# A change to a kernel

A Trainium2 kernel in raw Bass. Each change is traced through the code before it is run; then its result is given, and at the end why.

## The kernel

This version passes the check below.

~~~python
import concourse.bass as bass
from concourse import mybir
from contextlib import ExitStack
F32 = mybir.dt.float32
I32 = mybir.dt.int32
I16 = mybir.dt.int16
F16 = mybir.dt.float16
BF16 = mybir.dt.bfloat16
ALU = mybir.AluOpType
ACT = mybir.ActivationFunctionType
AX = mybir.AxisListType
PE_ENGINE = mybir.EngineType.PE
DVE_ENGINE = mybir.EngineType.DVE
def gnn_layer(nc, x, src, dst, edge, eps, W1, b1, gamma1, beta1, W2, b2, gamma2, beta2, out, h_rows, tables):
    P = 128
    N, D = x.shape
    E = src.shape[0]
    F = W1.shape[1]
    FC = F // P
    NBLK = -(-N // P)
    NREST = N - (NBLK - 1) * P
    NT = -(-E // P)
    TREST = E - (NT - 1) * P
    NCH = -(-NT // P)
    NTP = NCH * P
    CROW = NT - 1 - (NCH - 1) * P
    PAD = 30000
    SETS, ST, GT = 6, 6, 16
    CT = SETS * ST
    T = CT + GT
    NSTEP = (NT - 1) // T
    TAILG = NT - NSTEP * T - CT
    assert NSTEP % 2 == 0 and 0 < TAILG <= GT
    WT = 7
    WS = 30
    WG = 76
    COVER = 21
    AB = 3
    AR = -(-NBLK // AB)
    RING = 3
    WC = SETS * WS
    NBASE = SETS + 1
    K = 16
    NG = NT // K
    TT = NT - NG * K
    NACC = max(N + 100, NBLK * P)
    Q = 512
    NQ = -(-N // Q)
    LN_EPS = 1e-5
    ctx = ExitStack()
    with ctx:
        def sb(name, shape, dt=F32):
            return ctx.enter_context(nc.sbuf_tensor(name, shape, dt))
        def sem(name):
            return ctx.enter_context(nc.semaphore(name))
        sizes = [RING * ST * D, 2 * GT * D, 2 * GT * D, 2 * NBLK * WC // 2, 2 * ST * AB * AR * WT // 2]
        at = [sum(sizes[:i]) for i in range(len(sizes) + 1)]
        stage = sb("stage", [P, at[-1]])
        e_cnt = stage[:, at[0]:at[1]].rearrange("p (r k d) -> p r k d", r=RING, k=ST)
        e_gat = stage[:, at[1]:at[2]].rearrange("p (b k d) -> p b k d", b=2, k=GT)
        g_gat = stage[:, at[2]:at[3]].rearrange("p (b k d) -> p b k d", b=2, k=GT)
        cnt = stage[:, at[3]:at[4]].bitcast(F16).rearrange("p (b a w) -> p b a w", b=2, a=NBLK)
        zhot = stage[:, at[4]:at[5]].bitcast(F16).rearrange("p (b k w) -> p b k w", b=2, k=ST)
        BD = NBLK * D
        xs = stage[:, 0:BD].rearrange("p (i d) -> p i d", d=D)
        hs = stage[:, BD:2 * BD].rearrange("p (i d) -> p i d", d=D)
        left = stage[:, 2 * BD:3 * BD].rearrange("p (i d) -> p i d", d=D)
        stats = stage[:, 3 * BD:3 * BD + 6 * NBLK].rearrange("p (i s) -> p i s", s=6)
        row0 = stage[:, 3 * BD + 6 * NBLK:3 * BD + 6 * NBLK + P]
        LN = 3 * BD + 6 * NBLK + P
        mv = stage[:, LN:LN + 2 * NBLK].rearrange("p (i s) -> p i s", s=2)
        rstd = stage[:, LN + 2 * NBLK:LN + 3 * NBLK]
        nmr = stage[:, LN + 3 * NBLK:LN + 4 * NBLK]
        y1 = stage[:, 0:FC * NQ * Q].rearrange("p (c n) -> p c n", c=FC)
        hback = stage[:, FC * NQ * Q:FC * NQ * Q + BD].rearrange("p (i d) -> p i d", d=D)
        AFTER = FC * NQ * Q + BD
        w1s = stage[:, AFTER:AFTER + F]
        w2s = stage[:, AFTER + F:AFTER + F + FC * D].rearrange("p (c d) -> p c d", c=FC)
        bstat = stage[:, AFTER + 2 * F:AFTER + 2 * F + FC * NQ * 6].rearrange("p (c q s) -> p c q s", c=FC, q=NQ)
        ebuf = stage[:, at[1]:at[1] + K * D].rearrange("p (k d) -> p k d", k=K)
        gbuf = stage[:, at[2]:at[2] + K * D].rearrange("p (k d) -> p k d", k=K)
        onehot = stage[:, at[3]:at[3] + K * P].rearrange("p (k w) -> p k w", k=K)
        rel_w = stage[:, at[4]:at[4] + K]
        acc = sb("acc", [P, 2, NACC])
        accf = acc[:, :, :].rearrange("p a n -> p (a n)")
        raw_i = accf[:, 0:4 * NTP].bitcast(I32).rearrange("p (a c e) -> p a c e", a=4, c=NCH)
        raw_f = accf[:, NTP:4 * NTP].rearrange("p (a c e) -> p a c e", a=3, c=NCH)
        idxT = accf[:, 4 * NTP:7 * NTP].rearrange("p (a t) -> p a t", a=3)
        tmp = [accf[:, j * NTP:(j + 1) * NTP] for j in range(3)]
        y2 = acc[:, 1, :]
        otile = acc[:, 0, 0:NBLK * P].rearrange("p (i d) -> p i d", d=D)
        hp = sb("hp", [P, 3, NBLK, D], BF16)
        xback = hp[:, :, :, :].rearrange("p a i d -> p (a i d)").bitcast(F32)[:, 0:BD].rearrange("p (i d) -> p i d", d=D)
        sd = hp[:, :, :, :].rearrange("p a i d -> p (a i d)").bitcast(F32)[:, 0:2 * NTP].rearrange("p (a t) -> p a t", a=2)
        key = sb("key", [P, NTP], F16)
        row = sb("row", [P, NTP], BF16)
        rel = sb("rel", [P, NTP], BF16)
        gat_src = sb("gat_src", [P, NSTEP + 1, GT], I16)
        gat_flat = gat_src[:, :, :].rearrange("p i g -> p (i g)")
        off_i = sb("off_i", [P, NTP], I32)
        base_i = sb("base_i", [P, (NSTEP + 1) * NBASE], I32)
        idx_ring = sb("idx_ring", [P, 2, GT], I32)
        rhot = sb("rhot", [P, 2, ST, P], BF16)
        dhot = sb("dhot", [P, 2, T, WT])
        dhot_b = sb("dhot_b", [P, 2, T, WT], BF16)
        e_last = sb("e_last", [P, D])
        zk = sb("zk", [P, AB * AR * WT], F16)
        iota_b = sb("iota_b", [P, P], BF16)
        ident = sb("ident", [P, P])
        ones = sb("ones", [P, P])
        ones_b = sb("ones_b", [P, P], BF16)
        zero_b = sb("zero_b", [P, P], BF16)
        wbase = sb("wbase", [P, NBLK])
        eps_c = sb("eps_c", [P, 1])
        viol = sb("viol", [P, 8])
        flag = sb("flag", [P, 1], I32)
        prm = sb("prm", [P, 9])
        epsb = sb("epsb", [P, 1])
        bmv = sb("bmv", [P, FC, 2])
        bsc = sb("bsc", [P, FC, 3])
        ps = ctx.enter_context(nc.psum_tensor("ps", [P, 8, Q], F32))
        bank = [ps[:, i, :] for i in range(8)]
        set_ps = [[bank[AB * b + j][:, 0:AR * WS].rearrange("p (a w) -> p a w", a=AR) for j in range(AB)] for b in range(2)]
        ed = bank[6].rearrange("p (a n) -> p a n", a=2)
        prod = bank[7][:, 0:WC]
        psf = ps[:, :, :].rearrange("p b n -> p (b n)")
        x_in, idx_in, prm_in = sem("x_in"), sem("idx_in"), sem("prm_in")
        c_fill, const_ok, pads = sem("c_fill"), sem("const_ok"), sem("pads")
        ln_stats, ln_scale, h_done = sem("ln_stats"), sem("ln_scale"), sem("h_done")
        act_sq, h_out, split_done = sem("act_sq"), sem("h_out"), sem("split_done")
        idx_float, idx_bank, idx_taken = sem("idx_float"), sem("idx_bank"), sem("idx_taken")
        firsts, viol_ok, viol_sum = sem("firsts"), sem("viol_ok"), sem("viol_sum")
        tables_ok, tables_out, tables_in = sem("tables_ok"), sem("tables_out"), sem("tables_in")
        setup_done, last_edges = sem("setup_done"), sem("last_edges")
        chain = sem("chain")
        passed = {n: sem("passed_" + n) for n in ("sync", "gpsimd", "tensor", "vector")}
        set_free = sem("set_free")
        hot_ready = sem("hot_ready")
        cnt_ready = sem("cnt_ready")
        ring_free = sem("ring_free")
        cnt_landed = [sem(f"cnt_landed{r}") for r in range(RING)]
        step_summed = sem("step_summed")
        dhot_ready = sem("dhot_ready")
        idx_ready = sem("idx_ready")
        gat_e = [sem(f"gat_e{b}") for b in range(2)]
        gat_h = [sem(f"gat_h{b}") for b in range(2)]
        gat_ready = sem("gat_ready")
        prod_done = sem("prod_done")
        prod_taken = sem("prod_taken")
        ed_taken = sem("ed_taken")
        acc_add = sem("acc_add")
        sums_done = sem("sums_done")
        sl = {n: sem("slow_" + n) for n in ("loaded", "gathered", "idx", "onehot", "mm", "added", "tail", "step")}
        back_in, zT, z_ready = sem("back_in"), sem("zT"), sem("z_ready")
        mm1, y_out, y_stat = sem("mm1"), sem("y_out"), sem("y_stat")
        bn_stat, bn_coef, y_norm = sem("bn_stat"), sem("bn_coef"), sem("y_norm")
        mm2, y2_out, o_T, o_ready, stored = sem("mm2"), sem("y2_out"), sem("o_T"), sem("o_ready"), sem("stored")
        block = ctx.enter_context(nc.Block())
        TPB = Q // P
        HB = [list(range(i, min(i + TPB, NBLK))) for i in range(0, NBLK, TPB)]
        IB = [(a, list(range(i, min(i + TPB, NCH)))) for a in range(3) for i in range(0, NCH, TPB)]
        def steps(eng, body):
            for i in range(2):
                body(i, 0, i, "first" if i == 0 else "whole")
            with eng.Fori(1, NSTEP // 2) as u:
                for b in range(2):
                    body(u * 2 + b, u, b, "whole")
            body(NSTEP, NSTEP // 2, 0, "last")
        @block.sync
        def _(sp):
            sp.wait_ge(pads, 2)
            for a, v in enumerate((src, dst)):
                full = (NCH - 1) * P * P
                sp.dma_start(raw_i[:, a, 0:NCH - 1, :], v[0:full].rearrange("(c p e) -> p c e", p=P, e=P)).then_inc(idx_in, 16)
                sp.dma_start(raw_i[0:CROW, a, NCH - 1, :], v[full:full + CROW * P].rearrange("(p e) -> p e", e=P)).then_inc(idx_in, 16)
                sp.dma_start(raw_i[CROW:CROW + 1, a, NCH - 1, 0:TREST], v[E - TREST:E].rearrange("(p e) -> p e", p=1)).then_inc(idx_in, 16)
            sp.dma_start(xs[:, 0:NBLK - 1, :], x[0:(NBLK - 1) * P, :].rearrange("(i p) d -> p i d", p=P)).then_inc(x_in, 16)
            sp.dma_start(xs[0:NREST, NBLK - 1, :], x[(NBLK - 1) * P:N, :]).then_inc(x_in, 16)
            sp.dma_start(e_last[0:TREST, :], edge[E - TREST:E, :]).then_inc(last_edges, 16)
            with nc.allow_non_contiguous_dma(reason="short parameter vectors"):
                for j, v in enumerate((b1, gamma1, beta1)):
                    sp.dma_start(prm[:, FC * j:FC * j + FC], v.rearrange("(c p) -> p c", p=P)).then_inc(prm_in, 16)
                for j, v in enumerate((b2, gamma2, beta2)):
                    sp.dma_start(prm[:, 3 * FC + j:3 * FC + j + 1], v.rearrange("(p c) -> p c", c=1)).then_inc(prm_in, 16)
                sp.dma_start(epsb[:, :], eps.rearrange("(p c) -> p c", c=1).to_broadcast([P, 1])).then_inc(prm_in, 16)
            sp.wait_ge(h_done, 1)
            sp.dma_start(h_rows[0:(NBLK - 1) * P, :].rearrange("(i p) d -> p i d", p=P), hs[:, 0:NBLK - 1, :]).then_inc(h_out, 16)
            sp.dma_start(h_rows[(NBLK - 1) * P:N, :], hs[0:NREST, NBLK - 1, :]).then_inc(h_out, 16)
            sp.wait_ge(tables_ok, 1)
            sp.dma_start(tables, accf[:, 4 * NTP:6 * NTP]).then_inc(tables_out, 16)
            sp.wait_ge(h_out, 32)
            sp.wait_ge(setup_done, 1)
            slow = sp.value_load(flag[0:1, 0:1], min_val=0, max_val=8 * E)
            with sp.If(slow < 1):
                def load_step(i, u, b, kind):
                    sp.wait_ge(step_summed, i + 1)
                    sp.sem_inc(passed["sync"], 1)
                    lo = i * (T * P) + CT * P
                    if kind == "last":
                        sp.dma_start(e_gat[:, b, 0:TAILG - 1, :], edge[lo:lo + (TAILG - 1) * P, :].rearrange("(k p) d -> p k d", p=P)).then_inc(gat_e[b], 16)
                    else:
                        for h in range(2):
                            n = GT // 2
                            sp.dma_start(e_gat[:, b, h * n:(h + 1) * n, :],
                                         edge[bass.ds(lo + h * n * P, n * P), :].rearrange("(k p) d -> p k d", p=P)).then_inc(gat_e[b], 16)
                    for s in range(SETS):
                        r = (SETS * b + s) % RING
                        sp.wait_ge(ring_free, i * SETS + s + 1)
                        sp.sem_inc(passed["sync"], 1)
                        sp.dma_start(e_cnt[:, r], edge[bass.ds(i * (T * P) + s * ST * P, ST * P), :].rearrange("(k p) d -> p k d", p=P)).then_inc(cnt_landed[r], 16)
                steps(sp, load_step)
            with sp.Else():
                sp.dma_start(sd.rearrange("p a t -> p (a t)"), tables).then_inc(tables_in, 16)
                with sp.Fori(0, NG) as g:
                    sp.wait_ge(sl["added"], g * NBLK + 1)
                    sp.sem_inc(passed["sync"], 1)
                    for h in range(2):
                        n = K // 2
                        sp.dma_start(ebuf[:, h * n:(h + 1) * n, :],
                                     edge[bass.ds(g * (K * P) + h * n * P, n * P), :].rearrange("(k p) d -> p k d", p=P)).then_inc(sl["loaded"], 16)
                sp.wait_ge(sl["added"], NG * NBLK + 2)
                lo = NG * K * P
                sp.dma_start(ebuf[:, 0:TT - 1, :], edge[lo:lo + (TT - 1) * P, :].rearrange("(k p) d -> p k d", p=P)).then_inc(sl["loaded"], 16)
                sp.dma_start(ebuf[0:TREST, TT - 1, :], edge[E - TREST:E, :]).then_inc(sl["loaded"], 16)
            sp.wait_ge(sums_done, 1)
            for v, buf in ((h_rows, hback), (x, xback)):
                sp.dma_start(buf[:, 0:NBLK - 1, :], v[0:(NBLK - 1) * P, :].rearrange("(i p) d -> p i d", p=P)).then_inc(back_in, 16)
                sp.dma_start(buf[0:NREST, NBLK - 1, :], v[(NBLK - 1) * P:N, :]).then_inc(back_in, 16)
            sp.dma_start(w1s, W1).then_inc(back_in, 16)
            sp.dma_start(w2s, W2.rearrange("(c p) d -> p c d", p=P)).then_inc(back_in, 16)
            n_out = 0
            for i, blks in enumerate(HB):
                sp.wait_ge(o_ready, i + 1)
                lo, n = blks[0], len(blks)
                if blks[-1] == NBLK - 1:
                    n -= 1
                    sp.dma_start(out[(NBLK - 1) * P:N, :], otile[0:NREST, NBLK - 1, :]).then_inc(stored, 16)
                    n_out += 1
                if n:
                    sp.dma_start(out[lo * P:(lo + n) * P, :].rearrange("(i p) d -> p i d", p=P), otile[:, lo:lo + n, :]).then_inc(stored, 16)
                    n_out += 1
            sp.wait_ge(stored, 16 * n_out)
        @block.gpsimd
        def _(gp):
            def iota_to(t, pattern):
                nc.gpsimd.iota(t, pattern, base=0, channel_multiplier=0, allow_small_or_imprecise_dtypes=True).then_inc(const_ok, 1)
            nc.gpsimd.memset(ones[:, :], 1.0).then_inc(c_fill, 1)
            nc.gpsimd.memset(ones_b[:, :], 1.0)
            nc.gpsimd.memset(zero_b[:, :], 0.0)
            iota_to(zk[:, :], [[1, AB * AR * WT]])
            iota_to(iota_b[:, :], [[1, P]])
            iota_to(wbase[:, :], [[P, NBLK]])
            gp.wait_ge(c_fill, 1)
            nc.gpsimd.affine_select(out=ident[:, :], in_=ones[:, :], compare_op=ALU.is_equal, fill=0.0, base=0,
                                    pattern=[[-1, P]], channel_multiplier=1).then_inc(const_ok, 1)
            nc.gpsimd.affine_select(out=row0, in_=ones[:, :], compare_op=ALU.is_equal, fill=0.0, base=0,
                                    pattern=[[0, P]], channel_multiplier=1).then_inc(const_ok, 1)
            gp.wait_ge(h_out, 32)
            gp.wait_ge(setup_done, 1)
            def gathers(buf, b, tiles, landed):
                for k in range(tiles):
                    gp.indirect_dma_start(buf[:, k, :], None, h_rows[:, :],
                                          bass.IndirectOffsetOnAxis(ap=idx_ring[:, b, k:k + 1], axis=0)).then_inc(landed, 16)
            slow = gp.value_load(flag[0:1, 0:1], min_val=0, max_val=8 * E)
            with gp.If(slow < 1):
                def gather_step(i, u, b, kind):
                    gp.wait_ge(idx_ready, i + 1)
                    gp.sem_inc(passed["gpsimd"], 1)
                    gathers(g_gat[:, b], b, TAILG if kind == "last" else GT, gat_h[b])
                steps(gp, gather_step)
            with gp.Else():
                with gp.Fori(0, NG) as g:
                    gp.wait_ge(sl["idx"], g + 1)
                    gp.sem_inc(passed["gpsimd"], 1)
                    gathers(gbuf, 0, K, sl["gathered"])
                gp.wait_ge(sl["idx"], NG + 1)
                gathers(gbuf, 0, TT, sl["gathered"])
        @block.scalar
        def _(ac):
            ac.wait_ge(ln_stats, 1)
            nc.scalar.activation(rstd, mv[:, :, 1], ACT.Sqrt, bias=eps_c[:, :], scale=1.0).then_inc(act_sq, 1)
            ac.wait_ge(ln_scale, 1)
            for i in range(NBLK):
                last = nc.scalar.activation(hs[:, i, :], xs[:, i, :], ACT.Relu, bias=nmr[:, i:i + 1], scale=rstd[:, i:i + 1])
            last.then_inc(h_done, 1)
            ac.wait_ge(h_done, 1)
            nc.scalar.activation(hp[:, 0], hs[:, :, :], ACT.Copy).then_inc(split_done, 1)
            ac.wait_ge(split_done, 2)
            nc.scalar.activation(hp[:, 1], left[:, :, :], ACT.Copy).then_inc(split_done, 1)
            ac.wait_ge(split_done, 4)
            nc.scalar.activation(hp[:, 2], left[:, :, :], ACT.Copy).then_inc(split_done, 1)
            ac.wait_ge(setup_done, 1)
            slow = ac.value_load(flag[0:1, 0:1], min_val=0, max_val=8 * E)
            with ac.If(slow < 1):
                def count_step(i, u, b, kind):
                    ac.wait_ge(prod_done, i + 1)
                    for s in range(SETS):
                        ac.wait_ge(set_free, i * SETS + s + 3)
                        for j in range(AB):
                            n = min(AR, NBLK - j * AR)
                            last = nc.scalar.activation(cnt[:, b, j * AR:j * AR + n, s * WS:(s + 1) * WS],
                                                        set_ps[s % 2][j][:, 0:n, :], ACT.Copy)
                        last.then_inc(cnt_ready, 1)
                steps(ac, count_step)
            t = 0
            for q in range(NQ):
                for c in range(FC):
                    n = min(Q, N - q * Q)
                    ac.wait_ge(mm1, t + 1)
                    nc.scalar.activation(y1[:, c, q * Q:q * Q + n], bank[4 + t % 4][:, 0:n], ACT.Identity,
                                         bias=prm[:, c:c + 1], scale=1.0).then_inc(y_out, 1)
                    t += 1
            ac.wait_ge(bn_stat, 1)
            nc.scalar.activation(bsc[:, :, 2], bmv[:, :, 1], ACT.Sqrt, bias=eps_c[:, :], scale=1.0).then_inc(act_sq, 1)
            ac.wait_ge(bn_coef, 1)
            for q in range(NQ):
                for c in range(FC):
                    n = min(Q, N - q * Q)
                    nc.scalar.activation(y1[:, c, q * Q:q * Q + n], y1[:, c, q * Q:q * Q + n], ACT.Relu,
                                         bias=bsc[:, c, 1:2], scale=bsc[:, c, 0:1]).then_inc(y_norm, 1)
            ac.wait_ge(bn_stat, 2)
            nc.scalar.activation(bsc[:, 0:1, 2], bmv[:, 0:1, 1], ACT.Sqrt, bias=eps_c[:, :], scale=1.0).then_inc(act_sq, 1)
            ac.wait_ge(bn_coef, 2)
            for q in range(NQ):
                n = min(Q, N - q * Q)
                nc.scalar.activation(y2[:, q * Q:q * Q + n], y2[:, q * Q:q * Q + n], ACT.Relu,
                                     bias=bsc[:, 0, 1:2], scale=bsc[:, 0, 0:1]).then_inc(y_norm, 1)
        @block.vector
        def _(ve):
            n_chain = [0]
            def link(ins):
                n_chain[0] += 1
                ins.then_inc(chain, 1)
                ve.wait_ge(chain, n_chain[0])
            nc.vector.memset(xs[:, NBLK - 1, :], 0.0)
            nc.vector.memset(e_last[:, :], 0.0).then_inc(pads, 1)
            nc.vector.memset(raw_i[:, 0, NCH - 1, :], 0)
            nc.vector.memset(raw_i[:, 1, NCH - 1, :], PAD).then_inc(pads, 1)
            nc.vector.memset(eps_c[:, :], LN_EPS)
            ve.wait_ge(idx_in, 96)
            nc.vector.tensor_scalar(raw_i[:, 2], raw_i[:, 0], 7, None, ALU.logical_shift_right)
            link(nc.vector.tensor_scalar(raw_i[:, 3], raw_i[:, 0], P - 1, None, ALU.bitwise_and))
            nc.vector.tensor_copy(raw_f[:, :], raw_i[:, 1:4]).then_inc(idx_float, 1)
            ve.wait_ge(x_in, 32)
            for i in range(NBLK):
                last = nc.vector.bn_stats(stats[:, i, :], xs[:, i, :])
            link(last)
            for i in range(NBLK):
                last = nc.vector.bn_aggr(mv[:, i, :], stats[:, i, :])
            last.then_inc(ln_stats, 1)
            ve.wait_ge(act_sq, 1)
            link(nc.vector.reciprocal(rstd, rstd))
            nc.vector.scalar_tensor_tensor(out=nmr, in0=mv[:, :, 0], scalar=-1.0, in1=rstd,
                                           op0=ALU.mult, op1=ALU.mult).then_inc(ln_scale, 1)
            for n, (a, cs) in enumerate(IB):
                ve.wait_ge(idx_bank, n + 1)
                w = len(cs) * P
                last = nc.vector.tensor_copy(idxT[:, a, cs[0] * P:cs[0] * P + w], bank[4 + n % 4][:, 0:w])
                last.then_inc(idx_taken, 1)
            ve.wait_ge(firsts, 1)
            bt, relf, chk = tmp
            link(nc.vector.tensor_copy(bt, psf[:, 0:NTP]))
            link(nc.vector.tensor_tensor(relf, idxT[:, 0], bt, ALU.subtract))
            nc.vector.tensor_copy(rel[:, :], relf)
            nc.vector.tensor_copy(row[:, :], idxT[:, 2])
            nc.vector.scalar_tensor_tensor(out=key[:, :], in0=idxT[:, 1], scalar=float(WT), in1=relf, op0=ALU.mult, op1=ALU.add)
            link(nc.vector.scalar_tensor_tensor(out=idxT[:, 1], in0=idxT[:, 1], scalar=float(P), in1=idxT[:, 2], op0=ALU.mult, op1=ALU.add))
            nc.vector.tensor_copy(gat_src[:, :, :], idxT[:, 1, 0:(NSTEP + 1) * T].rearrange("p (i t) -> p i t", t=T)[:, :, CT:T]).then_inc(tables_ok, 1)
            chk1 = chk[:, 0:NT]
            link(nc.vector.tensor_scalar(chk1, relf[:, 0:NT], float(WT), None, ALU.is_ge))
            link(nc.vector.scalar_tensor_tensor(out=chk1, in0=relf[:, 0:NT], scalar=PAD / 2.0, in1=chk1, op0=ALU.is_lt, op1=ALU.mult))
            link(nc.vector.scalar_tensor_tensor(out=chk1, in0=relf[:, 0:NT], scalar=0.0, in1=chk1, op0=ALU.is_lt, op1=ALU.add))
            link(nc.vector.tensor_reduce(viol[:, 0:1], chk1, axis=AX.X, op=ALU.add))
            TI = (NSTEP + 1) * T
            btv = bt[:, 0:TI].rearrange("p (i t) -> p i t", t=T)
            offv = relf[:, 0:TI].rearrange("p (i t) -> p i t", t=T)
            chkv = chk[:, 0:TI].rearrange("p (i t) -> p i t", t=T)
            for s in range(SETS):
                nc.vector.tensor_tensor(offv[:, :, s * ST:(s + 1) * ST], btv[:, :, s * ST:(s + 1) * ST],
                                        btv[:, :, s * ST:s * ST + 1].to_broadcast([P, NSTEP + 1, ST]), ALU.subtract)
            link(nc.vector.tensor_tensor(offv[:, :, CT:T], btv[:, :, CT:T], btv[:, :, CT:CT + 1].to_broadcast([P, NSTEP + 1, GT]), ALU.subtract))
            nc.vector.tensor_copy(base_i[:, :].rearrange("p (i s) -> p i s", s=NBASE), btv[:, :, 0:CT + 1:ST])
            nc.vector.tensor_copy(off_i[:, 0:TI], relf[:, 0:TI])
            link(nc.vector.tensor_scalar(chkv[:, :, 0:CT], offv[:, :, 0:CT], float(WS - WT), None, ALU.is_gt))
            link(nc.vector.tensor_reduce(viol[:, 1:2], chkv[:, :, 0:CT], axis=AX.XY, op=ALU.add))
            link(nc.vector.memset(chk, 0.0))
            link(nc.vector.tensor_scalar(chkv[:, 0:NSTEP, CT:T], offv[:, 0:NSTEP, CT:T], float(WG - WT), None, ALU.is_gt))
            link(nc.vector.tensor_scalar(chkv[:, NSTEP:NSTEP + 1, CT:CT + TAILG], offv[:, NSTEP:NSTEP + 1, CT:CT + TAILG], float(WG - WT), None, ALU.is_gt))
            link(nc.vector.tensor_reduce(viol[:, 2:3], chk, axis=AX.X, op=ALU.add))
            link(nc.vector.tensor_scalar(chk[:, 0:NT], relf[:, 0:NT], 0.0, None, ALU.is_lt))
            link(nc.vector.tensor_reduce(viol[:, 3:4], chk[:, 0:NT], axis=AX.X, op=ALU.add))
            link(nc.vector.memset(chk, 0.0))
            for s in range(SETS):
                link(nc.vector.tensor_tensor(chkv[:, :, s * ST + 1:(s + 1) * ST], offv[:, :, s * ST + 1:(s + 1) * ST],
                                             offv[:, :, s * ST:(s + 1) * ST - 1], ALU.subtract))
            link(nc.vector.tensor_scalar(chk, chk, float(WT), None, ALU.is_gt))
            link(nc.vector.tensor_reduce(viol[:, 4:5], chk, axis=AX.X, op=ALU.add))
            lastv = offv[:, :, ST - 1:CT:ST]
            link(nc.vector.tensor_scalar(chkv[:, :, 0:SETS], lastv, float(COVER - WT), None, ALU.is_lt))
            link(nc.vector.tensor_reduce(viol[:, 5:6], chkv[:, :, 0:SETS], axis=AX.XY, op=ALU.add))
            nc.vector.tensor_reduce(viol[:, 6:7], viol[:, 0:6], axis=AX.X, op=ALU.add).then_inc(viol_ok, 1)
            ve.wait_ge(split_done, 1)
            nc.vector.tensor_tensor(left[:, :, :], hs[:, :, :], hp[:, 0], ALU.subtract).then_inc(split_done, 1)
            ve.wait_ge(split_done, 3)
            nc.vector.tensor_tensor(left[:, :, :], left[:, :, :], hp[:, 1], ALU.subtract).then_inc(split_done, 1)
            ve.wait_ge(tables_out, 16)
            link(nc.vector.memset(acc[:, :, :], 0.0))
            ve.wait_ge(viol_sum, 1)
            link(nc.vector.tensor_copy(flag[:, :], bank[4][:, 0:1]))
            ve.wait_ge(const_ok, 5)
            ve.wait_ge(split_done, 5)
            ve.sem_inc(setup_done, 1)
            slow = ve.value_load(flag[0:1, 0:1], min_val=0, max_val=8 * E)
            with ve.If(slow < 1):
                for s_, credit in ((set_free, 2), (cnt_ready, 2), (ring_free, RING), (step_summed, 2), (prod_done, 2),
                                   (prod_taken, 1), (ed_taken, 1), (acc_add, 1)):
                    ve.sem_inc(s_, credit)
                nc.vector.tensor_copy(idx_ring[:, 0, :], gat_src[:, 0, :]).then_inc(idx_ready, 1)
                ADDS = NBASE + SETS
                def bases(i, n):
                    return nc.values_load_multi_w_load_instructions(base_i[0:1, bass.ds(i * NBASE, n)], engines=(DVE_ENGINE,),
                                                                    min_val=0, max_val=N - 1)[1]
                def add_edges(i):
                    base = bases(i, NBASE)
                    ve.wait_ge(step_summed, i + 3)
                    for s in range(NBASE):
                        w = WS if s < SETS else WG
                        a = acc[:, :, bass.ds(base[s], w)]
                        ve.wait_ge(acc_add, i * ADDS + s + 1)
                        nc.vector.tensor_tensor(a, a, ed[:, :, s * WS:s * WS + w], ALU.add).then_inc(acc_add, 1)
                    ve.wait_ge(acc_add, i * ADDS + NBASE + 1)
                    nc.vector.memset(ed[:, :, 0:SETS * WS + WG], 0.0).then_inc(ed_taken, 1)
                def add_products(i):
                    base = bases(i, SETS)
                    ve.wait_ge(prod_done, i + 3)
                    for s in range(SETS):
                        a = acc[:, 0, bass.ds(base[s], WS)]
                        ve.wait_ge(acc_add, i * ADDS + NBASE + s + 1)
                        nc.vector.tensor_tensor(a, a, prod[:, s * WS:(s + 1) * WS], ALU.add).then_inc(acc_add, 1)
                    ve.wait_ge(acc_add, i * ADDS + ADDS + 1)
                    nc.vector.memset(prod, 0.0).then_inc(prod_taken, 1)
                def hots(i, s):
                    ve.wait_ge(set_free, i * SETS + s + 1)
                    for k in range(ST):
                        t = i * T + (s * ST + k)
                        nc.vector.tensor_scalar(zhot[:, s % 2, k, :], zk[:, :], key[:, bass.ds(t, 1)], None, ALU.is_equal)
                        last = nc.vector.tensor_scalar(rhot[:, s % 2, k, :], iota_b[:, :], row[:, bass.ds(t, 1)], None, ALU.is_equal)
                    last.then_inc(hot_ready, 1)
                def one_step(i, u, b, kind):
                    g = TAILG if kind == "last" else GT
                    ve.wait_ge(step_summed, i + 1)
                    for t in (dhot, dhot_b):
                        last = nc.vector.tensor_tensor(t[:, b, 0:CT + g, :], iota_b[:, 0:WT].unsqueeze(1).to_broadcast([P, CT + g, WT]),
                                                       rel[:, bass.ds(i * T, CT + g)].unsqueeze(2).to_broadcast([P, CT + g, WT]), ALU.is_equal)
                    last.then_inc(dhot_ready, 1)
                    hots(i, 0)
                    hots(i, 1)
                    if kind != "first":
                        add_edges(i - 1)
                    if kind != "last":
                        ve.wait_ge(step_summed, i + 2)
                        nc.vector.tensor_copy(idx_ring[:, 1 - b, :], gat_flat[:, bass.ds(i * GT + GT, GT)]).then_inc(idx_ready, 1)
                    hots(i, 2)
                    if kind != "first":
                        add_products(i - 1)
                    hots(i, 3)
                    hots(i, 4)
                    if kind == "last":
                        ve.wait_ge(gat_e[b], u * 32 + 16)
                        ve.wait_ge(gat_h[b], u * (16 * GT) + 16 * TAILG)
                        ve.wait_ge(last_edges, 16)
                        nc.vector.tensor_tensor(e_gat[:, b, 0:g - 1, :], e_gat[:, b, 0:g - 1, :], g_gat[:, b, 0:g - 1, :], ALU.add)
                        nc.vector.tensor_tensor(e_last[:, :], e_last[:, :], g_gat[:, b, g - 1, :], ALU.add).then_inc(gat_ready, 1)
                    else:
                        ve.wait_ge(gat_e[b], u * 32 + 32)
                        ve.wait_ge(gat_h[b], u * (16 * GT) + 16 * GT)
                        nc.vector.tensor_tensor(e_gat[:, b], e_gat[:, b], g_gat[:, b], ALU.add).then_inc(gat_ready, 1)
                    hots(i, 5)
                steps(ve, one_step)
                add_edges(NSTEP)
                add_products(NSTEP)
                ve.wait_ge(acc_add, (NSTEP + 1) * ADDS + 1)
                ve.sem_inc(sums_done, 1)
            with ve.Else():
                ve.wait_ge(tables_in, 16)
                ve.sem_inc(sl["added"], 1)
                def window(g, w, tiles, dests):
                    nth = g * NBLK + w
                    nc.vector.tensor_copy(rel_w[:, 0:tiles], dests).then_inc(sl["step"], 1)
                    ve.wait_ge(sl["step"], nth * 2 + 1)
                    nc.vector.tensor_tensor(rel_w[:, 0:tiles], rel_w[:, 0:tiles], wbase[:, bass.ds(w, 1)].to_broadcast([P, tiles]),
                                            ALU.subtract).then_inc(sl["step"], 1)
                    ve.wait_ge(sl["step"], nth * 2 + 2)
                    nc.vector.tensor_tensor(onehot[:, 0:tiles, :], iota_b[:, :].unsqueeze(1).to_broadcast([P, tiles, P]),
                                            rel_w[:, 0:tiles].unsqueeze(2).to_broadcast([P, tiles, P]), ALU.is_equal).then_inc(sl["onehot"], 1)
                    ve.wait_ge(sl["mm"], nth + 1)
                    for j in range(2):
                        a = acc[:, j, bass.ds(w * P, P)]
                        last = nc.vector.tensor_tensor(a, a, bank[6 + j][:, 0:P], ALU.add)
                    return last
                with ve.Fori(0, NG) as g:
                    nc.vector.tensor_copy(idx_ring[:, 0, 0:K], sd[:, 1, bass.ds(g * K, K)]).then_inc(sl["idx"], 1)
                    with ve.Fori(0, NBLK) as w:
                        window(g, w, K, sd[:, 0, bass.ds(g * K, K)]).then_inc(sl["added"], 1)
                        ve.wait_ge(sl["added"], g * NBLK + w + 2)
                nc.vector.memset(ebuf[:, TT - 1, :], 0.0).then_inc(sl["added"], 1)
                nc.vector.tensor_copy(idx_ring[:, 0, 0:TT], sd[:, 1, NG * K:NT]).then_inc(sl["idx"], 1)
                with ve.Fori(0, NBLK) as w:
                    window(NG, w, TT, sd[:, 0, NG * K:NT]).then_inc(sl["tail"], 1)
                    ve.wait_ge(sl["tail"], w + 1)
                ve.sem_inc(sums_done, 1)
            ve.wait_ge(prm_in, 112)
            link(nc.vector.tensor_scalar(acc[:, 1, 0:N], acc[:, 1, 0:N], 1.0, None, ALU.max))
            link(nc.vector.reciprocal(acc[:, 1, 0:N], acc[:, 1, 0:N]))
            link(nc.vector.tensor_tensor(acc[:, 0, 0:N], acc[:, 0, 0:N], acc[:, 1, 0:N], ALU.mult))
            link(nc.vector.tensor_scalar(epsb[:, :], epsb[:, :], 1.0, None, ALU.add))
            def stat_chunk(q):
                n = min(Q, N - q * Q)
                for c in range(FC):
                    ve.wait_ge(y_out, q * FC + c + 1)
                    last = nc.vector.bn_stats(bstat[:, c, q, :], y1[:, c, q * Q:q * Q + n])
                return last
            for q in range(NQ):
                n = min(Q, N - q * Q)
                ve.wait_ge(zT, q + 1)
                nc.vector.scalar_tensor_tensor(out=acc[:, 0, q * Q:q * Q + n], in0=bank[q % 4][:, 0:n], scalar=epsb[:, :],
                                               in1=acc[:, 0, q * Q:q * Q + n], op0=ALU.mult, op1=ALU.add).then_inc(z_ready, 1)
                if q >= 2:
                    stat_chunk(q - 2)
            stat_chunk(NQ - 2)
            last = stat_chunk(NQ - 1)
            def scale_shift(last, nch, pg, pb, sq):
                link(last)
                for cc in range(nch):
                    last = nc.vector.bn_aggr(bmv[:, cc, :], bstat[:, cc, :, :].rearrange("p q s -> p (q s)"))
                last.then_inc(bn_stat, 1)
                ve.wait_ge(act_sq, sq)
                link(nc.vector.reciprocal(bsc[:, 0:nch, 2], bsc[:, 0:nch, 2]))
                link(nc.vector.tensor_tensor(bsc[:, 0:nch, 0], prm[:, pg:pg + nch], bsc[:, 0:nch, 2], ALU.mult))
                link(nc.vector.tensor_tensor(bsc[:, 0:nch, 1], bmv[:, 0:nch, 0], bsc[:, 0:nch, 0], ALU.mult))
                nc.vector.tensor_tensor(bsc[:, 0:nch, 1], prm[:, pb:pb + nch], bsc[:, 0:nch, 1], ALU.subtract).then_inc(bn_coef, 1)
            scale_shift(last, FC, FC, 2 * FC, 2)
            for q in range(NQ):
                n = min(Q, N - q * Q)
                ve.wait_ge(mm2, q + 1)
                nc.vector.tensor_scalar(y2[:, q * Q:q * Q + n], bank[q % 8][:, 0:n], prm[:, 3 * FC:3 * FC + 1], None, ALU.add).then_inc(y2_out, 1)
                ve.wait_ge(y2_out, q + 1)
                last = nc.vector.bn_stats(bstat[:, 0, q, :], y2[:, q * Q:q * Q + n])
            scale_shift(last, 1, 3 * FC + 1, 3 * FC + 2, 3)
            ve.wait_ge(back_in, 96)
            for i, blks in enumerate(HB):
                ve.wait_ge(o_T, i + 1)
                w = len(blks) * P
                lo = blks[0]
                rows = NREST if blks == [NBLK - 1] else P
                nc.vector.tensor_tensor(otile[0:rows, lo:lo + len(blks), :], xback[0:rows, lo:lo + len(blks), :],
                                        bank[i % 8][0:rows, 0:w].rearrange("p (i d) -> p i d", d=D), ALU.add).then_inc(o_ready, 1)
        @block.tensor
        def _(te):
            te.wait_ge(const_ok, 5)
            te.wait_ge(idx_float, 1)
            for n, (a, cs) in enumerate(IB):
                if n >= 4:
                    te.wait_ge(idx_taken, n - 3)
                for j, c in enumerate(cs):
                    last = nc.tensor.transpose(bank[4 + n % 4][:, j * P:(j + 1) * P], raw_f[:, a, c, :], ident[:, :])
                last.then_inc(idx_bank, 1)
            te.wait_ge(idx_taken, len(IB))
            for q in range(0, NTP, Q):
                n = min(Q, NTP - q)
                last = nc.tensor.matmul(psf[:, q:q + n], row0, idxT[:, 0, q:q + n], start=True, stop=True)
            last.then_inc(firsts, 1)
            te.wait_ge(viol_ok, 1)
            nc.tensor.matmul(bank[4][:, 0:1], ones[:, :], viol[:, 6:7], start=True, stop=True).then_inc(viol_sum, 1)
            te.wait_ge(setup_done, 1)
            slow = te.value_load(flag[0:1, 0:1], min_val=0, max_val=8 * E)
            with te.If(slow < 1):
                for j in (6, 7):
                    for h in range(2):
                        nc.tensor.matmul(bank[j][:, h * Q // 2:(h + 1) * Q // 2], zero_b[:, :], zk[:, 0:Q // 2], start=(h == 0), stop=True,
                                         skip_group_check=True)
                def places(t, n, most):
                    return nc.values_load_multi_w_load_instructions(off_i[0:1, bass.ds(t, n)], engines=(PE_ENGINE,),
                                                                    min_val=0, max_val=most - WT,
                                                                    skip_runtime_bounds_check_because="the flag says that all places fit")[1]
                def count(i, u, b, s):
                    offs = places(i * T + s * ST, ST, WS)
                    te.wait_ge(cnt_ready, i * SETS + s + 1)
                    te.wait_ge(hot_ready, i * SETS + s + 1)
                    for j in range(AB):
                        nc.tensor.matmul(set_ps[s % 2][j][:, :, COVER:WS], zero_b[:, :],
                                         zk[:, 0:AR * (WS - COVER)].rearrange("p (a w) -> p a w", a=AR),
                                         start=True, stop=False, skip_group_check=True)
                    for k in range(ST):
                        for j in range(AB):
                            o = set_ps[s % 2][j]
                            o = o[:, :, 0:WT] if k == 0 else o[:, :, bass.ds(offs[k], WT)]
                            last = nc.tensor.matmul(o, rhot[:, s % 2, k, :],
                                                    zhot[:, s % 2, k, j * AR * WT:(j + 1) * AR * WT].rearrange("p (a w) -> p a w", a=AR),
                                                    start=False, stop=(k == ST - 1), skip_group_check=True)
                    last.then_inc(set_free, 1)
                    return offs
                def sum_tile(col, edges, b, t):
                    nc.tensor.matmul(ed[:, 0, bass.ds(col, WT)], edges, dhot[:, b, t, :], start=False, stop=True, skip_group_check=True)
                    return nc.tensor.matmul(ed[:, 1, bass.ds(col, WT)], ones_b[:, :], dhot_b[:, b, t, :], start=False, stop=True,
                                            skip_group_check=True)
                def sum_set(i, u, b, s, offs):
                    r = (SETS * b + s) % RING
                    te.wait_ge(cnt_landed[r], u * (16 * 2 * SETS // RING) + ((SETS * b + s) // RING + 1) * 16)
                    for k in range(ST):
                        last = sum_tile(offs[k] + s * WS if k else s * WS, e_cnt[:, r, k, :], b, s * ST + k)
                    last.then_inc(ring_free, 1)
                def product(i, b):
                    te.wait_ge(cnt_ready, i * SETS + (SETS + 2))
                    te.wait_ge(prod_taken, i + 1)
                    for a in range(NBLK):
                        for p_ in range(3):
                            last = nc.tensor.matmul(prod, hp[:, p_, a, :], cnt[:, b, a, :], start=False, stop=True, skip_group_check=True)
                    last.then_inc(prod_done, 1)
                def pe_step(i, u, b, kind):
                    offs = count(i, u, b, 0)
                    if kind != "first":
                        product(i - 1, 1 - b)
                    te.wait_ge(ed_taken, i + 1)
                    te.wait_ge(dhot_ready, i + 1)
                    sum_set(i, u, b, 0, offs)
                    for s in range(1, SETS):
                        offs = count(i, u, b, s)
                        sum_set(i, u, b, s, offs)
                    g = TAILG if kind == "last" else GT
                    te.wait_ge(gat_ready, i + 1)
                    for k0 in range(0, g, 5):
                        offs = places(i * T + CT + k0, min(5, g - k0), WG)
                        for k in range(k0, min(k0 + 5, g)):
                            edges = e_last[:, :] if kind == "last" and k == g - 1 else e_gat[:, b, k, :]
                            last = sum_tile(offs[k - k0] + SETS * WS, edges, b, CT + k)
                    last.then_inc(step_summed, 1)
                steps(te, pe_step)
                product(NSTEP, 0)
            with te.Else():
                def group(tiles):
                    for k in range(tiles):
                        nc.tensor.matmul(bank[6][:, 0:P], ebuf[:, k, :], onehot[:, k, :], start=(k == 0), stop=False)
                        nc.tensor.matmul(bank[6][:, 0:P], gbuf[:, k, :], onehot[:, k, :], start=False, stop=(k == tiles - 1))
                        last = nc.tensor.matmul(bank[7][:, 0:P], ones[:, :], onehot[:, k, :], start=(k == 0), stop=(k == tiles - 1))
                    return last
                with te.Fori(0, NG) as g:
                    te.wait_ge(sl["loaded"], g * 32 + 32)
                    te.wait_ge(sl["gathered"], g * (16 * K) + 16 * K)
                    te.sem_inc(passed["tensor"], 1)
                    with te.Fori(0, NBLK) as w:
                        te.wait_ge(sl["onehot"], g * NBLK + w + 1)
                        group(K).then_inc(sl["mm"], 1)
                te.wait_ge(sl["loaded"], NG * 32 + 32)
                te.wait_ge(sl["gathered"], NG * 16 * K + 16 * TT)
                with te.Fori(0, NBLK) as w:
                    te.wait_ge(sl["onehot"], w + (NG * NBLK + 1))
                    group(TT).then_inc(sl["mm"], 1)
            def layer1(q):
                te.wait_ge(z_ready, q + 1)
                n = min(Q, N - q * Q)
                for c in range(FC):
                    t = q * FC + c
                    if t >= 4:
                        te.wait_ge(y_out, t - 3)
                    nc.tensor.matmul(bank[4 + t % 4][:, 0:n], w1s[:, c * P:(c + 1) * P], acc[:, 0, q * Q:q * Q + n],
                                     start=True, stop=True).then_inc(mm1, 1)
            te.wait_ge(back_in, 96)
            for q in range(NQ):
                if q >= 4:
                    te.wait_ge(z_ready, q - 3)
                for j, c in enumerate(HB[q]):
                    w = min(P, N - c * P)
                    last = nc.tensor.transpose(bank[q % 4][:, j * P:j * P + w], hback[0:w, c, :], ident[0:w, 0:w])
                last.then_inc(zT, 1)
                if q:
                    layer1(q - 1)
            layer1(NQ - 1)
            te.wait_ge(y_out, NQ * FC)
            for q in range(NQ):
                n = min(Q, N - q * Q)
                te.wait_ge(y_norm, (q + 1) * FC)
                if q >= 8:
                    te.wait_ge(y2_out, q - 7)
                for c in range(FC):
                    last = nc.tensor.matmul(bank[q % 8][:, 0:n], w2s[:, c, :], y1[:, c, q * Q:q * Q + n],
                                            start=(c == 0), stop=(c == FC - 1))
                last.then_inc(mm2, 1)
            te.wait_ge(y2_out, NQ)
            for i, blks in enumerate(HB):
                te.wait_ge(y_norm, NQ * FC + i + 1)
                if i >= 8:
                    te.wait_ge(o_ready, i - 7)
                for j, c in enumerate(blks):
                    w = min(P, N - c * P)
                    last = nc.tensor.transpose(bank[i % 8][0:w, j * P:(j + 1) * P], y2[:, c * P:c * P + w], ident[:, :])
                last.then_inc(o_T, 1)
_INS = ['x', 'src', 'dst', 'edge_attr_128', 'L0_gnn_eps', 'L0_gnn_W1', 'L0_gnn_b1', 'L0_gnn_gamma1', 'L0_gnn_beta1',
        'L0_gnn_W2', 'L0_gnn_b2', 'L0_gnn_gamma2', 'L0_gnn_beta2']
def kernel(**inputs):
    import numpy as _np
    import concourse.bacc as _bacc
    from concourse import mybir as _mybir
    from concourse.bass_utils import run_bass_kernel_spmd as _run
    nc = _bacc.Bacc("TRN2", target_bir_lowering=False, num_devices=1)
    arrays, args = {}, []
    for name in _INS:
        a = _np.ascontiguousarray(inputs[name])
        arrays[f"in_{name}"] = a
        args.append(nc.dram_tensor(f"in_{name}", a.shape, _mybir.dt.from_np(a.dtype), kind="ExternalInput").ap())
    shape = inputs['x'].shape
    args.append(nc.dram_tensor("out_x", shape, _mybir.dt.float32, kind="ExternalOutput").ap())
    args.append(nc.dram_tensor("h_rows", shape, _mybir.dt.float32, kind="Internal").ap())
    n_tables = 2 * (-(-inputs['src'].shape[0] // 128 ** 2)) * 128
    args.append(nc.dram_tensor("tables", (128, n_tables), _mybir.dt.float32, kind="Internal").ap())
    gnn_layer(nc, *args)
    r = _run(nc, [arrays], core_ids=[0])
    return r.results[0]["out_x"]
~~~

## The check

Each version is built for the chip and then run in the instruction-level simulator with its race detector on. The run must end, and the outputs must be finite and agree with the reference within bounds. A version can fail by a data race, a semaphore race, a deadlock, NaN or inf, wrong values, a read of memory that it has not written, or a refusal by the build. The simulator fills memory that was never written with NaN and refuses most reads of bytes that still belong to an earlier tile.

## Change 1, to the kernel above

~~~diff
--- before.py
+++ after.py
@@ -384,8 +384,8 @@
             link(nc.vector.tensor_scalar(chkv[:, :, 0:CT], offv[:, :, 0:CT], float(WS - WT), None, ALU.is_gt))
             link(nc.vector.tensor_reduce(viol[:, 1:2], chkv[:, :, 0:CT], axis=AX.XY, op=ALU.add))
             link(nc.vector.memset(chk, 0.0))
-            link(nc.vector.tensor_scalar(chkv[:, 0:NSTEP, CT:T], offv[:, 0:NSTEP, CT:T], float(WG - WT), None, ALU.is_gt))
-            link(nc.vector.tensor_scalar(chkv[:, NSTEP:NSTEP + 1, CT:CT + TAILG], offv[:, NSTEP:NSTEP + 1, CT:CT + TAILG], float(WG - WT), None, ALU.is_gt))
+            link(nc.vector.tensor_scalar(chkv[:, 0:NSTEP, CT:T], offv[:, 0:NSTEP, CT:T], 5.0, None, ALU.is_gt))
+            link(nc.vector.tensor_scalar(chkv[:, NSTEP:NSTEP + 1, CT:CT + TAILG], offv[:, NSTEP:NSTEP + 1, CT:CT + TAILG], 5.0, None, ALU.is_gt))
             link(nc.vector.tensor_reduce(viol[:, 2:3], chk, axis=AX.X, op=ALU.add))
             link(nc.vector.tensor_scalar(chk[:, 0:NT], relf[:, 0:NT], 0.0, None, ALU.is_lt))
             link(nc.vector.tensor_reduce(viol[:, 3:4], chk[:, 0:NT], axis=AX.X, op=ALU.add))
~~~

### Trace

1. The diff has two hunks' worth of lines in the vector block, next to each other.
 - The first changes the threshold in `chkv[:, 0:NSTEP, CT:T]` from `float(WG - WT)` = 69.0 to 5.0.
 - The second makes the same change for the tail slice `CT:CT + TAILG`.
 - Both read `offv`, write `chk`, and feed `viol[:, 2:3]`. Shapes, banks and the `chain` count stay the same.

2. Are the new operands legal? An fp32 immediate replaces an fp32 immediate, with the same operation and the same `link`. The Trainium skill states that an instruction immediate is fp32. This closes.

3. What does the value steer? `viol[:, 6:7]` sums six counts, PE sums it over partitions into `bank[4]`, and `flag` is the result. All four `value_load` calls compare `slow < 1`. `offv` in the gathered columns is tile k's first destination minus that of tile 0, k = 0..15. The existing cover check demands at least 14 by the sixth tile of a set on fast data, so 15 tiles further surely exceeds 5. The flag becomes positive and every engine takes Else. If the data already took Else, nothing changes.

4. Does the flag stay under `max_val=8 * E`? Each of the six checks counts at most about one per edge slot, and the changed one covers only 16 of 52 columns. The sum stays below 8E. This closes.

5. Slow path, table load. `tables` holds dst and src from `idxT[:, 0:2]`; `idxT[:, 1]` was rebuilt and linked before `tables_ok`. `ve.wait_ge(tables_out, 16)` precedes the `acc` memset and `setup_done`, so the DRAM read into `sd` comes later. `sd` overlays `hp`; `split_done` 5 is waited for before `setup_done`. Closed.

6. Edge loads. `added` starts at 1. For g=0, SP waits 1; for g=1, NBLK+1; for middle g, g*NBLK+1, reached only after all windows of g-1. PE waits `loaded` at 32, 64, ... and SP cannot issue the next pair earlier, so no increments of another group fill the count. The Trainium skill warns of DMAs in flight sharing a semaphore; here only the full sum of one group is awaited. Closed.

7. Gathers. DVE writes `idx_ring[:, 0, 0:K]` and raises `idx` to g+1; Pool gathers 16 tiles, adding 256. PE waits 256, 512, ... Can DVE overwrite indices still being read? The last window of g-1 waits `mm`, which follows `gathered`, so no. `gbuf` is safe by the same chain.

8. One window. `step` reaches 2*nth+1, then 2*nth+2, then `onehot` nth+1. PE runs 48 matmuls, `mm` reaches nth+1, and DVE adds banks 6 and 7 into `acc`. Does PE overwrite a bank under a DVE read? The next `onehot` follows `ve.wait_ge(sl["added"], g * NBLK + w + 2)`, so no. Bank 6 has one group, first start at k=0; bank 7 has its own. Every add in bank 6 after k=0 uses start=False.

9. Tail. The memset of `ebuf[:, TT - 1, :]` raises `added` to NG*NBLK+2, matching SP's wait, before the `TREST` rows land. Padding has dst 30000, which matches no column, and src 0, a valid row. `loaded` is awaited at NG*32+32 and `gathered` at NG*256+16*TT. `mm` continues at NG*NBLK+w+1. Each `tail` wait matches.

10. Overlays. `onehot` needs 2048 words from `at[3]`; `rel_w` sits at `at[4]`, which is NBLK*180 words later. Overlap needs NBLK at most 11; N is not printed, but the window design suggests larger. This remains a small doubt.

11. After the branch. `sums_done` follows the last `tail` wait; `xback` then overwrites `sd`, all of whose readers have finished. Scalar has no Else and waits `mm1`. `e_last` has its DMA unawaited, but nobody touches it again. PE reuses banks 6 and 7 only after `back_in` 96. Closed.

12. Arithmetic. One-hots and edges are fp32 and counts exact, so sums and degrees equal the fast path's. The cost is far more matmuls, (NG+1)*NBLK windows of up to 48, so a run-time limit is the other doubt.

13. No fault is found: the stricter check diverts the work to a complete fallback. The riskiest new access is the write of `onehot` and reuse of banks 6 and 7 per window, closed by `ve.wait_ge(sl["mm"], nth + 1)` and the `added` wait. The forecast is a pass, with slowness as the residual risk.

Verdict before the run: it passes the check (chance of passing: 80 in 100).

### Result

The version failed with a semaphore race.

~~~text
SemaphoreRace: The program ends on core 0 but no engine of the core is ordered after these semaphore increments. Wait for each on core 0 before the program ends (a plain Pool drain also waits for Pool's own DMAs):
  semaphore $122 last_edges: SP (I-61) (incremented it to 16)
~~~

## Trying a fix

The message says that SP's increment of `last_edges` to 16 (semaphore $122, instruction I-61) has no engine of core 0 ordered after it when the program ends. SP issues the `e_last[0:TREST, :]` load before the branch, on both paths. Its only wait, `ve.wait_ge(last_edges, 16)`, stands in `one_step` for `kind == "last"`, inside `ve.If(slow < 1)`. Both 5.0 thresholds make the flag positive, so the vector engine takes Else and skips it. Step 11 saw the unawaited DMA and closed the point because nobody reads `e_last` again, but its completion must still precede the program's end. A repair can supply one wait for 16 on the slow path. SP could hold it too; the vector Else mirrors the fast path's wait. The other DMA semaphores incremented before the branch (`idx_in`, `x_in`, `prm_in`, `h_out`, `tables_out`) are awaited outside it.

~~~diff
--- before.py
+++ after.py
@@ -484,4 +484,5 @@
             with ve.Else():
                 ve.wait_ge(tables_in, 16)
+                ve.wait_ge(last_edges, 16)
                 ve.sem_inc(sl["added"], 1)
                 def window(g, w, tiles, dests):
~~~

The new wait orders the vector engine after the single `last_edges` increment of 16. SP issues that load after `pads` alone, well before the branch, so the wait cannot close a cycle, and nothing raises the count further. The fast path keeps its own wait and both thresholds stay at 5.0. What remains is a fault that the message may have hidden, such as wrong values from the slow path; its other counts were recounted and match, so a pass is likely. Chance of passing: 91 in 100.

The patched version passed the check.

The pass confirms that the one missing wait was the fault and that the slow path's results agree with the reference in the simulator; the patched version was not run on a chip. The patch cures the fault: it keeps both 5.0 thresholds and adds no wait to the fast path. Vector's slow-path start now also waits for a load it never reads. SP could wait beside `sp.wait_ge(stored, 16 * n_out)` instead, which would serve both paths.

## Why change 1 failed

The rule, from the message: some engine must be ordered after each DMA's semaphore increment before the program ends, whether or not the loaded bytes are read. The Trainium skill adds that completion is not FIFO per issuing engine; here SP's later wait on `stored` left the increment of `last_edges` uncovered, as the message shows. Before the change, the threshold WG - WT = 69 kept this input on the If path, which holds the wait.

On a chip the output is not harmed by the code shown, since Else never reads `e_last`.

The trace in hindsight. Step 11 assumed that an unawaited DMA matters only if its bytes are used, and never asked who is ordered after the increment. Listing every `then_inc` issued before the branch against its waits on each path would have shown one semaphore with a wait in If only.

Step 3 was right that Else is taken. Its "surely" rested on an inference about later tiles, which the result bears out: on the old path the wait would have been met. Step 3 also counted four `value_load` calls, while the code has five (`sp`, `gp`, `ac`, `ve` and `te`), and it sent every engine to Else, though Scalar has none, as step 11 says. Step 1 spoke of two hunks' worth, while the diff is one hunk with two changed lines. Step 13 called the fallback complete, repeating step 11's error. Step 12 said that the sums equal the fast path's: that holds for the whole-number degrees, while the fp32 sums are added in another order and may round differently. The doubts of steps 10 and 12, the `onehot` overlay and a run-time limit, did not come true: the patched version passed on the slow path.

To carry over. When a change flips a runtime branch, list each semaphore incremented before the branch and find a wait before the branch, on the newly taken path or after it. A DMA whose data goes unused still needs some engine ordered after its increment before the program ends.
